# A change to a kernel

A Trainium2 kernel in raw Bass. Each change is traced through the code before it is run; then its result is given, and at the end why.

## The inputs

From the reference program:

~~~python
kernel_name = 'mk_prb_d2_jaxref_r8_e3fe69'
~~~

The reference program's inputs, by name, type and shape:

~~~text
L0_attn_x: float32 [8, 512, 128]
L0_attn_Wqkv: float32 [384, 128]
L0_attn_bqkv: float32 [384]
L0_attn_gq: float32 [128]
L0_attn_gk: float32 [128]
L0_attn_Wout: float32 [128, 128]
L0_attn_bout: float32 [128]
L0_attn_gout: float32 [128]
L0_ffn_weight: float32 [128, 128]
L0_ffn_bias: float32 [128]
L1_attn_key: float32 [256, 2, 128]
L1_attn_value: float32 [256, 2, 128]
L1_attn_mag_q: float32 []
L1_attn_dir_q: float32 [128, 128]
L1_attn_A_q: float32 [8, 128]
L1_attn_B_q: float32 [128, 8]
L1_attn_bias_q: float32 [128]
L1_attn_mag_v: float32 []
L1_attn_dir_v: float32 [128, 128]
L1_attn_A_v: float32 [8, 128]
L1_attn_B_v: float32 [128, 8]
L1_attn_bias_v: float32 [128]
L1_attn_k_w: float32 [128, 128]
L1_attn_k_b: float32 [128]
L1_attn_out_w: float32 [128, 128]
L1_attn_out_b: float32 [128]
L1_ffn_w_gate: float32 [16, 128]
L1_ffn_w1_e: float32 [16, 64, 128]
L1_ffn_w3_e: float32 [16, 64, 128]
L1_ffn_w2_e: float32 [16, 128, 64]
L1_ffn_w1_s: float32 [128, 128]
L1_ffn_w3_s: float32 [128, 128]
L1_ffn_w2_s: float32 [128, 128]
~~~

## The kernel

This version passes the check below. Parts that the changes do not touch are left out, as marked.

~~~python
from contextlib import ExitStack
import numpy as np
import concourse.bass as bass
from concourse import mybir
ALU = mybir.AluOpType
ACT = mybir.ActivationFunctionType
AX_X = mybir.AxisListType.X
F32 = mybir.dt.float32
F32R = mybir.dt.float32r
I32 = mybir.dt.int32
P = 128
NB, L, D = 8, 512, 128
NJ = L // P
NT = NB * NJ
H, HD = 16, 8
# ... lines 16 to 19 left out
NE, EF = 16, 64
NG, EG = 4, NE // 4
TOPG, TOPK = 2, 4
NH = NT // 2
NPAIR = 6
NS = NE * EF // P + 1
FW = NS * P
QKV = 3 * D
QKVG = QKV + NE
# ... lines 29 to 33 left out
SCALE = HD ** -0.5
NSLOT = 2 * NJ
TH = NB // 2
NBIAS = QKV + 2 * D + QKVG
NROOT = 5 * NJ
NPART = (NS - 1) // 2
# ... lines 40 to 42 left out
def build(nc, d, out):
    with ExitStack() as ctx:
        def sb(name, shape, dt=F32):
            return ctx.enter_context(nc.sbuf_tensor(name, shape, dt))
        early = ctx.enter_context(ExitStack())
        def sba(name, shape, dt=F32):
            return early.enter_context(nc.sbuf_tensor(name, shape, dt))
        def bank(name):
            return ctx.enter_context(nc.psum_tensor(name, [P, 512], F32))
        def sem(name):
            return ctx.enter_context(nc.semaphore(name))
        def bc(ap, axis, n):
            ap = ap.unsqueeze(axis)
            shape = list(ap.shape)
            shape[axis] = n
            return ap.to_broadcast(shape)
        def f32(ap):
            return ap.bitcast(F32)
        def after(eng, s, n):
            if isinstance(n, int) and n <= 0:
                return
            eng.wait_ge(s, n)
        x = sb("x", [P, NB, NJ, D])
        ident = sb("ident", [P, P])
        qkv2 = sb("qkv2", [P, NB, NJ, QKVG])
        xT_hi = sb("xT_hi", [P, NB, NJ, P], F32R)
        xT_lo = sb("xT_lo", [P, NB, NJ, P], F32R)
        w1_hi = sb("w1_hi", [P, FW], F32R)
        w1_lo = sb("w1_lo", [P, FW], F32R)
        w3_hi = sb("w3_hi", [P, FW], F32R)
        w3_lo = sb("w3_lo", [P, FW], F32R)
# ... lines 74 to 80 stand in the diff
        rope_a = sba("rope_a", [P, NJ, 2 * D])
        rope_b = sba("rope_b", [P, NJ, 2 * D])
# ... lines 83 to 109 left out
        vu_n = sba("vu_n", [P, 4, 2])
        w_l1 = sba("w_l1", [P, QKVG])
        wl1_hi = sba("wl1_hi", [P, QKVG], F32R)
        wl1_lo = sba("wl1_lo", [P, QKVG], F32R)
# ... lines 114 to 127 left out
        vk_bd = sba("vk_bd", [P, D + H])
        den = sba("den", [P, 2, NJ, H])
# ... lines 130 to 135 stand in the diff
        table = nc.dram_tensor("comb_table", (NE, 2, NJ, TH, P), F32).ap()
        def tiles(b):
            return b[:, :].rearrange("p (j f) -> p j f", j=NJ)
# ... lines 139 to 146 left out
        ld_w3 = sem("ld_w3")
        ld_w2 = sem("ld_w2")
        comb_kept = sem("comb_kept")
# ... lines 150 to 165 left out
        wl1_scaled = sem("wl1_scaled")
        wl1_hi_ready = sem("wl1_hi_ready")
        wl1_ready = sem("wl1_ready")
        w1_hi_ready = sem("w1_hi_ready")
        w1_ready = sem("w1_ready")
        w3_hi_ready = sem("w3_hi_ready")
        w3_ready = sem("w3_ready")
        stats1_ready, stats2_ready = sem("stats1_ready"), sem("stats2_ready")
# ... lines 174 to 177 left out
        LNV, RSQ = 2, 5
# ... lines 179 to 210 left out
        xn2T_hi = sem("xn2T_hi")
        xn2T_lo = sem("xn2T_lo")
# ... lines 213 to 246 stand in the diff
        r_sig = sem("r_sig")
        r_step = sem("r_step")
        comb_ready = sem("comb_ready")
        combT_ps = sem("combT_ps")
        combT_ready = sem("combT_ready")
        g_ps = sem("g_ps")
        u_ps = sem("u_ps")
        sg_ready = sem("sg_ready")
        sgc_ready = sem("sgc_ready")
        hid_ready = sem("hid_ready")
        y_ps = sem("y_ps")
        yT_ready = sem("yT_ready")
        qk_prod = sem("qk_prod")
        qk_red = sem("qk_red")
        s_max = sem("s_max")
        s_sub = sem("s_sub")
        p_ready = sem("p_ready")
        pv_prod = sem("pv_prod")
        pv_red = sem("pv_red")
        p_sum = sem("p_sum")
        att_ready = sem("att_ready")
        attT_ps = sem("attT_ps")
        attT_ready = sem("attT_ready")
        yback_ps = sem("yback_ps")
        fin_ready = sem("fin_ready")
        fin_free = sem("fin_free")
        stored = sem("stored")
        STEPS = NB + 4
# ... lines 275 to 278 left out
        def run(i, k, part):
            c = chunk(i, k)
            if c is not None:
                part(c)
# ... lines 283 to 295 left out
        def pipeline(eng, step, last_step=None):
            for i in range(STEPS - 1):
                step(i)
            (last_step or step)(STEPS - 1)
        def at(i, n):
            return isinstance(i, int) and i == n
        def after_first(i):
            return not isinstance(i, int) or i > 0
        def before_last(i):
# ... lines 305 to 323 stand in the diff
            eng.sem_inc(waited[eng.engine], 1)
        block = ctx.enter_context(nc.Block())
        @block.sync
        def _(sp):
            xv = d["x"].rearrange("b (j p) f -> p b j f", p=P)
            sp.dma_start(x[:, 0], xv[:, 0]).then_inc(ld_x[0], 16)
            sp.dma_start(wqkv[:, :], d["wqkvT"]).then_inc(ld_w0, 16)
            sp.dma_start(rope_c[:, :, 0, :], d["c_cos"]).then_inc(ld_rope, 16)
            sp.dma_start(x[:, 1], xv[:, 1]).then_inc(ld_x[1], 16)
            sp.wait_ge(ld_w0, 48)
# ... lines 334 to 339 stand in the diff
            sp.dma_start(bout2[:, :], d["bout2"].rearrange("(p a) -> p a", a=1)).then_inc(ld_w2, 16)
            sp.sem_inc(fin_free, 2)
            ov = out.rearrange("b (j p) f -> p b j f", p=P)
            def keep_comb(half):
                sp.wait_ge(combT_ready, half + 1)
                settle(sp)
                for k in range(2):
                    for b in range(2):
                        sp.dma_start(table[:, half, :, 2 * k + b, :].rearrange("e j p -> j e p"),
                                     combT[NJ * NE * b:NJ * NE * (b + 1), half, k, :]).then_inc(comb_kept, 16)
            def spread(n, q):
                if n == NSLOT:
                    return
# ... lines 353 to 374 stand in the diff
            keep_comb(0)
# ... lines 376 to 392 stand in the diff
            act.dma_start(wd[:, :], d["w_ffn"]).then_inc(ld_w0, 16)
            act.dma_start(b_sel[:, :], d["c_bsel"]).then_inc(ld_const, 16)
            act.dma_start(ident[:, :], d["c_ident"]).then_inc(ld_const, 16)
# ... lines 396 to 399 left out
            def evac(dst, src, wait, free, signal, count=1):
                act.wait_ge(*wait)
                for f in free:
                    after(act, *f)
                act.activation(dst, src, ACT.Copy).then_inc(signal, count)
# ... lines 405 to 414 left out
            def vu_norm():
                act.wait_ge(vu_norm_ps, 1)
                act.activation(vu_n[:, 0, :], T1[:, 0:2], ACT.Sqrt).then_inc(vu_root, 1)
            def high_part(dst, src, *ready):
                act.wait_ge(*ready[:2])
                act.activation(dst, src, ACT.Copy).then_inc(ready[2], 1)
            def weights_of_step(i):
                if at(i, 2):
                    vu_squares()
                if at(i, 3):
# ... lines 425 to 436 stand in the diff
                                       scale=root[:, 4, k * NJ + j:k * NJ + j + 1])
                return a
            def xn_tiles(c):
                after(act, mx_y, c - 1)
# ... lines 441 to 454 left out
            def qkv_tile(j):
                def part(c):
# ... lines 457 to 463 left out
                    act.activation(v_ext[:, j, 0:D], q[:, 2 * D:QKV], ACT.Copy).then_inc(qkv_act, 1)
# ... lines 465 to 470 left out
                a.then_inc(out_sq, 1)
            def l1_tile(j):
# ... lines 473 to 478 stand in the diff
                act.activation(root[:, 1, :], root[:, 0, :], ACT.Sqrt).then_inc(rooted, 1)
            def step(i):
# ... lines 481 to 493 left out
                run(i, 1, qkv_tile(1))
# ... lines 495 to 504 stand in the diff
                run(i, 2, out_squares)
                run(i, 4, l1_tile(1))
                run_end(i, 4, l1_tile(2))
# ... lines 508 to 521 stand in the diff
                l1_tile(1)(NB - 2)
                act.wait_ge(rsqrt_step, RSQ * (i + 1))
                xn2_tiles(0)(NB - 1)
                xn2_tiles(1)(NB - 1)
# ... lines 526 to 567 stand in the diff
            pool.memset(v_ext[:, :, D:D + H], 1.0).then_inc(ones_set, 1)
            pool.memset(f32(bias2[:, :]), 0.0).then_inc(bias_zeroed, 1)
            at = 0
            for name, w in (("bqkv", QKV), ("bout", D), ("bffn", D)):
                pool.dma_start(b_raw[:, at:at + w], d[name].partition_broadcast(2)).then_inc(ld_bias, 16)
                at += w
            pool.dma_start(b_raw[:, at:at + QKVG], d["bl1"].partition_broadcast(2)).then_inc(ld_bias, 16)
# ... lines 575 to 601 left out
            def rope_add(c):
                after(pool, feat_ready, c)
                after(pool, qfT_ps, c)
                for h in range(2):
                    js = slice(2 * h, 2 * h + 2)
                    pool.wait_ge(qkv_rope, NJ * c + 2 * h + 2)
                    pool.tensor_tensor(rope_ab[:, js].rearrange("p j n f -> p j (n f)"), rope_a[:, js, :],
                                       rope_b[:, js, :], ALU.add).then_inc(rope_sum, 1)
            def residual(c):
# ... lines 611 to 621 stand in the diff
                settle(pool)
                pool.tensor_tensor(prod_qk[:, t % 2], bc(qkv2[:, TH * half + t, j, 0:D], 1, NB),
                                   qkv2[:, :, j, D:2 * D], ALU.mult).then_inc(qk_prod, 1)
            def products_pv(n, j):
                pool.wait_ge(p_ready, n + 1)
                for t in range(TH):
# ... lines 628 to 630 left out
                    pool.tensor_tensor(
                        prod_pv[:, t % 2].rearrange("p (h e) b -> p b h e", e=HD),
                        bc(prob[:, t].rearrange("p h b -> p b h"), 3, HD),
                        qkv2[:, :, j, 2 * D:QKV].rearrange("p b (h e) -> p b h e", e=HD),
                        ALU.mult).then_inc(pv_prod, 1)
# ... lines 636 to 665 stand in the diff
                for j in range(n):
                    t = pe.transpose(bank_[0:rows, j * P:(j + 1) * P], src(j), ident[:, :])
                t.then_inc(signal, 1)
            def mm(o, lhsT, rhs, start, stop):
                return pe.matmul(o, lhsT, rhs, start=start, stop=stop)
# ... lines 671 to 748 left out
            def l1_tile(j):
                def part(c):
# ... lines 751 to 753 left out
                    if at(c, 0) and j == 0:
                        pe.wait_ge(wl1_ready, 1)
                    if isinstance(c, int) and c >= LAST_L1:
                        pe.wait_ge(l1_kept, max(NJ * c + j - 2, NJ * LAST_L1))
                        pe.wait_ge(qkv_act, NT)
                    elif j > 0:
                        pe.wait_ge(l1_kept, NJ * c + j)
                    mm(q[:, 0:QKVG], ones2[:, :], bias_l1, True, False)
                    mm(q[:, 0:QKVG], xT_hi[:, c, j, :], wl1_hi[:, :], False, False)
# ... lines 763 to 768 stand in the diff
                run(i, 2, xd_transposes)
                run_next(i, 5, l1_tile(2))
                run(i, 1, qkv_tile(0))
                run(i, 2, qf_transposes)
                run_next(i, 5, l1_tile(3))
# ... lines 774 to 779 left out
                run(i, 2, attn_transposes(i))
# ... lines 781 to 786 stand in the diff
                    weights_l1()
                if at(i, 2):
                    vu_norm()
# ... lines 790 to 801 stand in the diff
            UB = (T0, T1)
            def down(n, s):
                pe.wait_ge(hid_ready, NS * n + s + 1)
                if s == 0:
                    after(pe, yT_ready, n)
                mm(VK[:, :], w2[:, s, :], hid[:, s % 3, :], s == 0, s == NS - 1).then_inc(y_ps, 1)
# ... lines 808 to 858 stand in the diff
            def stats(k, signal):
                def part(c):
                    if k == 0 and isinstance(c, int):
# ... lines 862 to 866 left out
                    t.then_inc(signal, 1)
                return part
            def ln_values(i):
# ... lines 870 to 878 left out
            def rms_values(i):
                run(i, 1, lambda c: dve.wait_ge(qkv_act, NJ * c + NJ))
                run(i, 2, lambda c: dve.wait_ge(out_sq, c + 1))
                V.tensor_scalar(root[:, 0, 2 * NJ:NROOT], ss[:, :], 1.0 / D, RMS_EPS, ALU.mult, ALU.add)\
                    .then_inc(rms_value, 1)
            def rsqrt(i):
                at = RSQ * i
# ... lines 886 to 938 left out
            def vu_sum():
                dve.wait_ge(vu_ps, 1)
                dve.wait_ge(ld_dora, 160)
                for n in range(2):
                    V.tensor_tensor(w_l1[:, 2 * n * D:(2 * n + 1) * D], dir2[:, n, :], ND0[:, n * D:(n + 1) * D],
                                    ALU.add).then_inc(vu_ready, 1)
# ... lines 945 to 956 left out
            def low_part(dst, src, hi, hi_ready, ready):
                dve.wait_ge(hi_ready, 1)
                V.tensor_tensor(dst, src, f32(hi), ALU.subtract).then_inc(ready, 1)
# ... lines 960 to 1000 left out
            def features(c):
# ... lines 1002 to 1005 left out
            def head_blocks(c):
                dve.wait_ge(vk_ps, c + 1)
                V.tensor_tensor(vk_bd[:, :], VK[:, 0:D + H], headmask[:, :], ALU.mult).then_inc(vk_ready, 1)
            def attention(c):
# ... lines 1010 to 1020 left out
            def projection_scaled(c):
# ... lines 1022 to 1026 left out
            def plus_ffn(c):
                dve.wait_ge(proj_scaled, c + 1)
                dve.wait_ge(ffn_ps, c + 1)
                V.tensor_tensor(l0_sum[:, :, :], l0_sum[:, :, :], tiles(ND1), ALU.add).then_inc(l0_ready, 1)
            def xn2T_lo_part(c):
# ... lines 1032 to 1097 stand in the diff
                r_done[0] += 1
            def routed():
# ... lines 1100 to 1104 left out
            def route_pairs(h):
                dve.wait_ge(r_sig, h + 1)
                s4 = by_group(scores_of(h))
                V.tensor_tensor(pairs[:, :, 0:3], s4[:, :, 0:3], s4[:, :, 1:4], ALU.add)
                V.tensor_tensor(pairs[:, :, 3:5], s4[:, :, 0:2], s4[:, :, 2:4], ALU.add)
                step_of(V.tensor_tensor(pairs[:, :, 5:6], s4[:, :, 0:1], s4[:, :, 3:4], ALU.add))
            def route_groups(h):
                routed()
                if h == 0:
                    V.memset(above[:, :, :, :], 0.0)
                step_of(V.tensor_reduce(gs[:, :], pairs[:, :, :], AX_X, ALU.max))
            def route_above(h):
# ... lines 1117 to 1125 left out
            def route_limits(h):
                routed()
                step_of(V.tensor_reduce(rank[:, :], above[:, :, :, :].rearrange("p t g f -> p (t g) f"), AX_X, ALU.add))
                routed()
                step_of(V.tensor_scalar(limit[:, :], rank[:, :], -3.0, 3.0 * TOPG - 1.0, ALU.mult, ALU.add))
            def route_masked(h):
                routed()
                step_of(V.tensor_tensor(by_group(masked[:, :, :]), by_group(scores_of(h)), bc(limit[:, :], 2, EG),
                                        ALU.min))
            def route_top(h):
                routed()
                for t in range(NH):
                    m = V.max(top[:, t, :], masked[:, t, :])
                step_of(m)
                routed()
                step_of(V.memset(top[:, :, TOPK:8], NONE))
            def route_chosen(h, part):
                if part == 0:
                    routed()
                for t in range(NH // 2 * part, NH // 2 * part + NH // 2):
                    m = V.match_replace(chosen[:, t, :], top[:, t, :], masked[:, t, :], MARK)
                if part == 1:
                    step_of(m)
            def route_weights(h):
                routed()
                step_of(V.scalar_tensor_tensor(wsel[:, :, :], chosen[:, :, :], MARK, scores_of(h), ALU.is_equal,
                                               ALU.mult))
            def route_sums(h):
                routed()
                step_of(V.tensor_reduce(wsum[:, 0, :], wsel[:, :, :], AX_X, ALU.add))
            def route_parts(h):
                routed()
                step_of(V.tensor_scalar(wsum[:, 1, :], wsum[:, 0, :], ROUTE_EPS, None, ALU.add))
                routed()
                step_of(V.reciprocal(wsum[:, 2, :], wsum[:, 1, :]))
            def route_comb(h):
# ... lines 1162 to 1186 stand in the diff
                    dve.wait_ge(sg_ready, NS * n + s + 1)
                    if s % 2 == 0:
                        dve.wait_ge(ld_cw[s // 2], 32 * (n + 1))
                    V.tensor_tensor(sgc[:, k, :], SB[k][:, :], cw[:, s // 2, s % 2, :], ALU.mult)\
                        .then_inc(sgc_ready, 1)
            def hidden(n, s, k):
                if s < NS - 1:
                    dve.wait_ge(sgc_ready, (NS - 1) * n + s + 1)
                else:
                    dve.wait_ge(sg_ready, NS * n + s + 1)
                dve.wait_ge(u_ps, NS * n + s + 1)
                after(dve, y_ps, NS * n + s - 2)
# ... lines 1199 to 1232 stand in the diff
    angle = np.outer(np.arange(L, dtype=f), inv_freq).astype(f).astype(np.float64)
    lay = lambda a: np.ascontiguousarray(np.tile(a, (1, H)).reshape(NJ, P, D).transpose(1, 0, 2)).astype(f)
    cos = np.repeat(np.cos(angle), 2, axis=1)
    sin = np.stack([-np.sin(angle), np.sin(angle)], axis=-1).reshape(L, HD)
    hs = np.kron(np.eye(H), np.ones((HD, 1))).astype(f)
# ... lines 1238 to 1276 left out
~~~

## The check

Each version is built for the chip and then run in the instruction-level simulator with its race detector on. The run must end, and the outputs must be finite and agree with the reference within bounds. A version can fail by a data race, a semaphore race, a deadlock, NaN or inf, wrong values, a read of memory that it has not written, or a refusal by the build. The simulator fills memory that was never written with NaN and refuses most reads of bytes that still belong to an earlier tile. The race detector takes semaphore waits and drains, with what follows from them, as order. Queue order serves between TensorE's matmuls and transposes, except in the row-tile case below; on another engine it does not order a compute instruction's write after an earlier compute instruction's read, whatever the distance. It also counts as data races, when nothing orders them, two engines on one PSUM bank and 32-partition quadrant, reads included; two matmuls from different row tiles of one tiling mode into one bank and quadrant; and two Pool instructions in which different Q7 cores both read or both write the same 16 partitions, the cores being counted from each operand's start partition. A wait on an engine's compute instruction covers its earlier compute instructions. Most reads of SBUF or PSUM bytes last written under another tensor's name are refused, padding included.

## Change 1, to the kernel above

~~~diff
--- before.py
+++ after.py
@@ -74,7 +74,6 @@
         w2 = sb("w2", [P, NS, D])
         wout2 = sb("wout2", [P, D])
         bout2 = sb("bout2", [P, 1])
-        wraw = sb("wraw", [P, FW])
         rope_c = sba("rope_c", [P, NJ, 2, D])
         rope_s = sba("rope_s", [P, NJ, 2, D])
         wqkv = sba("wqkv", [P, QKV])
@@ -130,6 +129,8 @@
         attn = sba("attn", [P, NJ, D])
         attnT = sba("attnT", [P, NJ, P])
         l0_sum = sba("l0_sum", [P, NJ, D])
+        wraw = sba("wraw", [P, FW])
+        w3raw = sba("w3raw", [P, FW])
         T0, T1, Q0, Q1, VK, ND0, ND1, Q2 = (
             bank(n) for n in ("T0", "T1", "Q0", "Q1", "VK", "ND0", "ND1", "Q2"))
         QB = (Q0, Q1)
@@ -213,34 +214,30 @@
         l1_ps = sem("l1_ps")
         l1_kept = sem("l1_kept")
         early.close()
-        routing = ctx.enter_context(ExitStack())
-        def sbr(name, shape, dt=F32):
-            return routing.enter_context(nc.sbuf_tensor(name, shape, dt))
-        sc = sbr("sc", [P, NT, NE])
-        pairs = sbr("pairs", [P, NH * NG, NPAIR])
-        gs = sbr("gs", [P, NH * NG])
-        above = sbr("above", [P, NH, NG, NG])
-        rank = sbr("rank", [P, NH * NG])
-        limit = sbr("limit", [P, NH * NG])
-        masked = sbr("masked", [P, NH, NE])
-        top = sbr("top", [P, NH, 8])
-        chosen = sbr("chosen", [P, NH, NE])
-        wsel = sbr("wsel", [P, NH, NE])
-        wsum = sbr("wsum", [P, 3, NH])
-        comb = sbr("comb", [P, NT, NE])
-        routing.close()
+        sc = sb("sc", [P, NT, NE])
+        pairs = sb("pairs", [P, NH * NG, NPAIR])
+        gs = sb("gs", [P, NH * NG])
+        above = sb("above", [P, NH, NG, NG])
+        rank = sb("rank", [P, NH * NG])
+        limit = sb("limit", [P, NH * NG])
+        masked = sb("masked", [P, NH, NE])
+        top = sb("top", [P, NH, 8])
+        chosen = sb("chosen", [P, NH, NE])
+        wsel = sb("wsel", [P, NH, NE])
+        wsum = sb("wsum", [P, 3, NH])
+        comb = sb("comb", [P, NT, NE])
+        combT = sb("combT", [P, 2, 2, P])
+        cw = sb("cw", [P, NPART, 2, TH * P])
+        prod_qk = sb("prod_qk", [P, 2, NB, D])
         prod_pv = sb("prod_pv", [P, 2, D, NB])
         psum_p = sb("psum_p", [P, 2, TH, H])
         att = sb("att", [P, TH, D])
         attT = sb("attT", [P, TH, P])
-        yT = sb("yT", [P, TH, P])
+        yT = sb("yT", [P, 2, TH, P])
         fin = sb("fin", [P, 2, TH, D])
         sg = sb("sg", [P, 512])
         sgc = sb("sgc", [P, 2, 512])
         hid = sb("hid", [P, 3, 512])
-        cw = sb("cw", [P, NPART, 2, TH * P])
-        combT = sb("combT", [P, 2, 2, P])
-        prod_qk = sb("prod_qk", [P, 2, NB, D])
         scr = sb("scr", [P, 2, TH, H, NB])
         smax = sb("smax", [P, TH, H])
         prob = sb("prob", [P, TH, H, NB])
@@ -305,19 +302,19 @@
             return not isinstance(i, int) or i < STEPS - 1
         def upto(c):
             return min(c, NB) if isinstance(c, int) else c
-        def slots(eng, slot):
-            for n in range(NSLOT):
-                slot(n, n // 2, n % 2)
         SB = (ND0, ND1)
-        COMB_AT = 1
+        NSLICE = NSLOT * NS
+        BASE = (5, 14, 23, 31, 40, 48, 57, 65)
+        LAST = BASE[NSLOT - 1] + 15
+        COMB_AT = BASE[0] + 15
         def comb_bank(h):
             return (T0, Q2)[h]
-        def side(half, s):
-            return (half + s) % 2
-        def follow(n, j, half):
-            if isinstance(n, int) and n == NSLOT - 1:
-                return None
-            return (j, 1) if half == 0 else (j + 1, 0)
+        def side(n, s):
+            return (n + s) % 2
+        def place(n):
+            return n % NJ, n // NJ
+        def units(k):
+            return [(u, k - BASE[u]) for u in range(NSLOT)]
         def blocks(t):
             return t[:, :, :].rearrange("p j (g f) -> p (j g) f", f=MXB)
         def settle(eng):
@@ -334,6 +331,8 @@
             sp.dma_start(x[:, 2:NB], xv[:, 2:NB]).then_inc(ld_x[2], 16)
             sp.dma_start(wraw[:, 0:FW - P], d["w1T"]).then_inc(ld_w1, 16)
             sp.dma_start(wraw[:, FW - P:FW], d["w1sT"]).then_inc(ld_w1, 16)
+            sp.dma_start(w3raw[:, 0:FW - P], d["w3T"]).then_inc(ld_w3, 16)
+            sp.dma_start(w3raw[:, FW - P:FW], d["w3sT"]).then_inc(ld_w3, 16)
             sp.dma_start(w2[:, 0:NS - 1, :], d["w2T"].rearrange("(s p) h -> p s h", p=P)).then_inc(ld_w2, 16)
             sp.dma_start(w2[:, NS - 1, :], d["w2sT"]).then_inc(ld_w2, 16)
             sp.dma_start(wout2[:, :], d["wout2T"]).then_inc(ld_w2, 16)
@@ -353,22 +352,26 @@
                 after(sp, sgc_ready, (NS - 1) * (n - 1) + 2 * q + 2)
                 settle(sp)
                 for r in range(2):
-                    src = table[4 * q + r:4 * q + r + 3:2, n % 2, n // 2].rearrange("s b p -> s (b p)")
+                    j, half = place(n)
+                    src = table[4 * q + r:4 * q + r + 3:2, half, j].rearrange("s b p -> s (b p)")
                     sp.dma_start(cw[64 * r:64 * r + 64, q], src.partition_broadcast(64)).then_inc(ld_cw[q], 16)
-            def slot(n, j, half):
+            def slot(n):
+                if n == NJ - 1:
+                    keep_comb(1)
+                    sp.wait_ge(comb_kept, 128)
                 spread(n + 1, 0)
+                if n > 1:
+                    store(n - 2)
                 spread(n + 1, 1)
-                if n > 0:
-                    store(n - 1)
                 spread(n + 1, 2)
-                if n > 0:
-                    stored_of(n - 1)
+                if n > 1:
+                    stored_of(n - 2)
                 spread(n + 1, 3)
             def store(n):
                 sp.wait_ge(fin_ready, n + 1)
                 settle(sp)
-                half = n % 2
-                sp.dma_start(ov[:, TH * half:TH * half + TH, n // 2, :], fin[:, half]).then_inc(stored, 16)
+                j, half = place(n)
+                sp.dma_start(ov[:, TH * half:TH * half + TH, j, :], fin[:, n % 2]).then_inc(stored, 16)
             def stored_of(n):
                 sp.wait_ge(stored, 16 * n + 16)
                 sp.sem_inc(fin_free, 1)
@@ -376,17 +379,17 @@
             sp.wait_ge(comb_kept, 64)
             for q in range(NPART):
                 spread(0, q)
-            keep_comb(1)
-            sp.wait_ge(comb_kept, 128)
-            slots(sp, slot)
-            store(NSLOT - 1)
-            stored_of(NSLOT - 1)
+            for n in range(NSLOT):
+                slot(n)
+            for n in range(NSLOT - 2, NSLOT):
+                store(n)
+                stored_of(n)
         def exp_of(act):
-            def run(n, half):
+            def run(n):
                 act.wait_ge(s_sub, n + 1)
                 after(act, pv_prod, TH * n)
                 after(act, p_sum, 2 * n)
-                act.activation(prob[:, :, :, :], scr[:, half], ACT.Exp, scale=SCALE).then_inc(p_ready, 1)
+                act.activation(prob[:, :, :, :], scr[:, n % 2], ACT.Exp, scale=SCALE).then_inc(p_ready, 1)
             return run
         @block.scalar
         def _(act):
@@ -425,12 +428,10 @@
                     vu_norm()
                 if at(i, 4):
                     high_part(wl1_hi[:, :], w_l1[:, :], wl1_scaled, 1, wl1_hi_ready)
-                if at(i, STEPS - 3):
+                if at(i, 2):
                     high_part(w1_hi[:, :], wraw[:, :], ld_w1, 32, w1_hi_ready)
-            def load_w3():
-                act.wait_ge(w1_ready, 1)
-                act.dma_start(wraw[:, 0:FW - P], d["w3T"]).then_inc(ld_w3, 16)
-                act.dma_start(wraw[:, FW - P:FW], d["w3sT"]).then_inc(ld_w3, 16)
+                if at(i, 3):
+                    high_part(w3_hi[:, :], w3raw[:, :], ld_w3, 32, w3_hi_ready)
             def normalise_tiles(dst, src, k, which):
                 for j in which:
                     a = act.activation(dst[:, j, :], src[:, j, :], ACT.Identity, bias=shift[:, k, j:j + 1],
@@ -473,6 +474,12 @@
                 def part(c):
                     evac(qkv2[:, c, j, :], l1_bank(c, j)[:, 0:QKVG], (l1_ps, NJ * c + j + 1), [], l1_kept)
                 return part
+            def sigmoid(h):
+                act.wait_ge(l1_kept, NH * (h + 1))
+                b = slice(TH * h, TH * h + TH)
+                act.activation(sc[:, NH * h:NH * h + NH, :],
+                               qkv2[:, b, :, QKV:QKVG].rearrange("p b j e -> p (b j) e"),
+                               ACT.Sigmoid).then_inc(r_sig, 1)
             def norms_rooted(i):
                 act.wait_ge(ln_value, LNV * (i + 1))
                 act.wait_ge(rms_value, i + 1)
@@ -495,10 +502,12 @@
                 if i > 0:
                     run(i, 0, xn_tiles)
                 run(i, 4, xn2T_hi_evac)
+                if at(i, STEPS - 3):
+                    sigmoid(0)
+                    act.activation(vu_n[:, 0, :], vu_n[:, 0, :], ACT.Sqrt)
                 run(i, 1, qkv_tile(2))
                 run(i, 2, attnT_evac)
                 if i == STEPS - 2:
-                    high_part(w3_hi[:, :], wraw[:, :], ld_w3, 32, w3_hi_ready)
                     return
                 run(i, 1, qkv_tile(3))
                 run(i, 4, l1_tile(0))
@@ -508,14 +517,10 @@
                 run_end(i, 4, l1_tile(3))
                 if at(i, 1):
                     evac(wdT[:, :], ND1[:, 0:P], (wdT_ps, 1), [], wdT_ready)
-                if at(i, STEPS - 3):
-                    load_w3()
-            def sigmoid(h):
-                act.wait_ge(l1_kept, NH * (h + 1))
-                b = slice(TH * h, TH * h + TH)
-                act.activation(sc[:, NH * h:NH * h + NH, :],
-                               qkv2[:, b, :, QKV:QKVG].rearrange("p b j e -> p (b j) e"),
-                               ACT.Sigmoid).then_inc(r_sig, 1)
+            def combT_evac(h):
+                act.wait_ge(combT_ps, h + 1)
+                act.activation(combT[:, h], comb_bank(h)[:, 0:2 * P].rearrange("p (k f) -> p k f", k=2), ACT.Copy)\
+                    .then_inc(combT_ready, 1)
             def last_step(i):
                 norms_rooted(i)
                 l1_tile(0)(NB - 2)
@@ -526,42 +531,45 @@
                 l1_tile(2)(NB - 2)
                 l1_tile(3)(NB - 2)
                 xn2T_hi_evac(NB - 1)
-                sigmoid(0)
-                for j in range(NJ):
-                    l1_tile(j)(NB - 1)
+                l1_tile(0)(NB - 1)
+                l1_tile(1)(NB - 1)
+                combT_evac(0)
+                l1_tile(2)(NB - 1)
+                l1_tile(3)(NB - 1)
             weights_l0()
             pipeline(act, step, last_step)
             sigmoid(1)
             exp_done = exp_of(act)
-            def combT_evac(h):
-                act.wait_ge(combT_ps, h + 1)
-                act.activation(combT[:, h], comb_bank(h)[:, 0:2 * P].rearrange("p (k f) -> p k f", k=2), ACT.Copy)\
-                    .then_inc(combT_ready, 1)
-            combT_evac(0)
-            def slot(n, j, half):
-                for s in range(NS):
-                    act.wait_ge(g_ps, NS * n + s + 1)
-                    if s >= 2:
-                        act.wait_ge(sgc_ready, (NS - 1) * n + s - 1)
-                    else:
-                        after(act, hid_ready, NS * n + s - 1)
-                    gated = SB[side(half, s)] if s < NS - 1 else sg
-                    act.activation(gated[:, :], QB[side(half, s)][:, :], ACT.Silu).then_inc(sg_ready, 1)
-                    if n == 0 and s == COMB_AT:
-                        combT_evac(1)
-                    if s == 1:
-                        exp_done(n, half)
-                        yT_evac(n)
-                    if s == 8:
-                        evac(attT[:, :, :], tiles(Q2), (attT_ps, n + 1), [], attT_ready)
+            def gate(n, s):
+                act.wait_ge(g_ps, NS * n + s + 1)
+                if s >= 2:
+                    act.wait_ge(sgc_ready, (NS - 1) * n + s - 1)
+                else:
+                    after(act, hid_ready, NS * n + s - 1)
+                gated = SB[side(n, s)] if s < NS - 1 else sg
+                act.activation(gated[:, :], QB[side(n, s)][:, :], ACT.Silu).then_inc(sg_ready, 1)
+            def attT_evac(u):
+                evac(attT[:, :, :], tiles(Q2), (attT_ps, u + 1), [(yback_ps, u)], attT_ready)
             def yT_evac(n):
-                if isinstance(n, int) and n == 0:
+                if n == 0:
                     return
                 act.wait_ge(y_ps, NS * n)
-                act.activation(yT[:, :, :], tiles(VK), ACT.Identity, bias=bout2[:, 0:1]).then_inc(yT_ready, 1)
+                after(act, yback_ps, n - 2)
+                act.activation(yT[:, (n - 1) % 2], tiles(VK), ACT.Identity, bias=bout2[:, 0:1]).then_inc(yT_ready, 1)
             act.wait_ge(ld_w2, 64)
-            slots(act, slot)
-            yT_evac(NSLOT)
+            for k in range(LAST):
+                n, s = divmod(k, NS)
+                if k < NSLICE:
+                    gate(n, s)
+                for u, p in units(k):
+                    if p == 1:
+                        exp_done(u)
+                    if p == 8:
+                        attT_evac(u)
+                if k == COMB_AT:
+                    combT_evac(1)
+                if s == 1 and n <= NSLOT:
+                    yT_evac(n)
         @block.gpsimd
         def _(pool):
             pool.memset(ones_raw[:, :], 1.0).then_inc(ones_set, 1)
@@ -611,11 +619,18 @@
                 pool.wait_ge(l0_ready, c + 1)
                 settle(pool)
                 pool.tensor_tensor(x[:, c], x[:, c], l0_sum[:, :, :], ALU.add).then_inc(x1_ready, 1)
+            def low_part(dst, src, hi, hi_ready, ready):
+                pool.wait_ge(hi_ready, 1)
+                pool.tensor_tensor(dst, src, f32(hi), ALU.subtract).then_inc(ready, 1)
             def step(i):
                 run(i, 1, mx_over_scale)
                 run(i, 3, residual)
                 run(i, 1, mx_round)
                 run(i, 1, rope_add)
+                if i == 2:
+                    low_part(w1_lo[:, :], wraw[:, :], w1_hi[:, :], w1_hi_ready, w1_ready)
+                if i == 3:
+                    low_part(w3_lo[:, :], w3raw[:, :], w3_hi[:, :], w3_hi_ready, w3_ready)
             pipeline(pool, step)
             def product_qk(n, t, j, half):
                 after(pool, qk_red, TH * n + t - 1)
@@ -636,30 +651,29 @@
             pool.wait_ge(l1_kept, NT)
             for t in range(TH):
                 product_qk(0, t, 0, 0)
-            pool.wait_ge(comb_ready, 2)
             def normalise(n):
                 pool.wait_ge(p_sum, 2 * n + 2)
                 pool.wait_ge(pv_red, TH * n + TH)
                 heads = lambda a: a[:, :, :].rearrange("p t (h e) -> p t h e", e=HD)
                 pool.tensor_tensor(heads(att), heads(att), bc(psum_p[:, 1], 3, HD), ALU.mult)\
                     .then_inc(att_ready, 1)
-            def less_max(n, half):
+            def less_max(n):
                 pool.wait_ge(s_max, n + 1)
-                pool.tensor_tensor(scr[:, half], scr[:, half], bc(smax[:, :, :], 3, NB), ALU.subtract)\
+                pool.tensor_tensor(scr[:, n % 2], scr[:, n % 2], bc(smax[:, :, :], 3, NB), ALU.subtract)\
                     .then_inc(s_sub, 1)
-            def slot(n, j, half):
-                nxt = follow(n, j, half)
+            def unit(n):
                 def next_qk(t):
-                    if nxt is not None:
-                        product_qk(n + 1, t, *nxt)
+                    if n + 1 < NSLOT:
+                        product_qk(n + 1, t, *place(n + 1))
                 next_qk(0)
-                less_max(n, half)
+                less_max(n)
                 next_qk(1)
-                products_pv(n, j)
+                products_pv(n, n % NJ)
                 next_qk(2)
                 next_qk(3)
                 normalise(n)
-            slots(pool, slot)
+            for n in range(NSLOT):
+                unit(n)
         @block.tensor
         def _(pe):
             def transposes(bank_, src, n=NJ, rows=P, signal=None):
@@ -763,6 +777,10 @@
                     mm(q[:, 0:QKVG], xT_hi[:, c, j, :], wl1_lo[:, :], False, False)
                     mm(q[:, 0:QKVG], xT_lo[:, c, j, :], wl1_hi[:, :], False, True).then_inc(l1_ps, 1)
                 return part
+            def comb_transposes(h):
+                pe.wait_ge(comb_ready, h + 1)
+                transposes(comb_bank(h), lambda k: comb[:, NH * h + 2 * NJ * k:NH * h + 2 * NJ * (k + 1), :]
+                           .rearrange("p t e -> p (t e)"), n=2, signal=combT_ps)
             def step(i):
                 run(i, 1, xn_transposes)
                 run(i, 3, ffn_product)
@@ -781,6 +799,8 @@
                 run(i, 4, l1_tile(0))
                 run(i, 2, output_product)
                 run(i, 4, l1_tile(1))
+                if at(i, STEPS - 1):
+                    comb_transposes(0)
                 run_end(i, 4, l1_tile(2))
                 run_end(i, 4, l1_tile(3))
                 if at(i, 1):
@@ -790,12 +810,8 @@
             weights_l0()
             pipeline(pe, step)
             pe.wait_ge(xn2T_lo, NB)
-            def comb_transposes(h):
-                pe.wait_ge(comb_ready, h + 1)
-                transposes(comb_bank(h), lambda k: comb[:, NH * h + 2 * NJ * k:NH * h + 2 * NJ * (k + 1), :]
-                           .rearrange("p t e -> p (t e)"), n=2, signal=combT_ps)
-            comb_transposes(0)
             pe.wait_ge(combT_ready, 1)
+            pe.wait_ge(l1_kept, NT)
             pe.wait_ge(w1_ready, 1)
             pe.wait_ge(w3_ready, 1)
             pe.wait_ge(ld_w2, 64)
@@ -808,51 +824,51 @@
             def down_two_before(n, s):
                 if s >= 2:
                     down(n, s - 2)
-                elif not (isinstance(n, int) and n == 0):
-                    if s == 1:
-                        attention_projection(n - 1)
+                elif n > 0:
                     down(n - 1, NS - 2 + s)
             def attention_transposes(n):
                 pe.wait_ge(att_ready, n + 1)
                 after(pe, fin_ready, n)
                 transposes(Q2, lambda t: att[:, t, :], signal=attT_ps)
-            def attention_projection(n):
+            def output_back(n):
+                pe.wait_ge(yT_ready, n + 1)
                 pe.wait_ge(attT_ready, n + 1)
-                mm(VK[:, :], wout2[:, :], attT[:, :, :].rearrange("p t f -> p (t f)"), False, False)
-            def output_transposes(n):
-                if isinstance(n, int) and n == 0:
-                    return
-                pe.wait_ge(yT_ready, n)
-                pe.wait_ge(attT_ready, n)
-                transposes(Q2, lambda t: yT[:, t, :], signal=yback_ps)
-            def slot(n, j, half):
+                for t in range(TH):
+                    pe.matmul(Q2[:, t * P:(t + 1) * P], yT[:, n % 2, t, :], ident[:, :], is_transpose=True, start=True,
+                              stop=False)
+                    m = mm(Q2[:, t * P:(t + 1) * P], attT[:, t, :], wout2[:, :], False, True)
+                m.then_inc(yback_ps, 1)
+            def gate_and_up(n, s):
+                j, half = place(n)
                 hi = xT_hi[:, TH * half:TH * half + TH, j, :]
                 lo = xT_lo[:, TH * half:TH * half + TH, j, :]
-                for s in range(NS):
-                    w = slice(s * P, (s + 1) * P)
-                    after(pe, sg_ready, NS * n + s - 1)
-                    g = QB[side(half, s)]
-                    mm(g[:, :], w1_hi[:, w], hi, True, False)
-                    mm(g[:, :], w1_hi[:, w], lo, False, False)
-                    mm(g[:, :], w1_lo[:, w], hi, False, True).then_inc(g_ps, 1)
-                    after(pe, hid_ready, NS * n + s - 1)
-                    u = UB[side(half, s)]
-                    mm(u[:, :], w3_hi[:, w], hi, True, False)
-                    mm(u[:, :], w3_hi[:, w], lo, False, False)
-                    mm(u[:, :], w3_lo[:, w], hi, False, True).then_inc(u_ps, 1)
+                w = slice(s * P, (s + 1) * P)
+                after(pe, sg_ready, NS * n + s - 1)
+                g = QB[side(n, s)]
+                mm(g[:, :], w1_hi[:, w], hi, True, False)
+                mm(g[:, :], w1_hi[:, w], lo, False, False)
+                mm(g[:, :], w1_lo[:, w], hi, False, True).then_inc(g_ps, 1)
+                after(pe, hid_ready, NS * n + s - 1)
+                u = UB[side(n, s)]
+                mm(u[:, :], w3_hi[:, w], hi, True, False)
+                mm(u[:, :], w3_hi[:, w], lo, False, False)
+                mm(u[:, :], w3_lo[:, w], hi, False, True).then_inc(u_ps, 1)
+            for k in range(LAST):
+                n, s = divmod(k, NS)
+                if k < NSLICE:
+                    gate_and_up(n, s)
+                if k < NSLICE + 2:
                     down_two_before(n, s)
-                    if n == 0 and s == COMB_AT:
-                        comb_transposes(1)
-                    if s == 3:
-                        output_transposes(n)
-                    if s == NS - 1:
-                        if n == 0:
+                for u, p in units(k):
+                    if p == 11:
+                        output_back(u)
+                    if p == 8:
+                        if u == 1:
                             pe.wait_ge(combT_ready, 2)
-                        attention_transposes(n)
-            slots(pe, slot)
-            for s in range(2):
-                down_two_before(NSLOT, s)
-            output_transposes(NSLOT)
+                        attention_transposes(u)
+                if k == COMB_AT:
+                    pe.wait_ge(fin_ready, 1)
+                    comb_transposes(1)
         @block.vector
         def _(dve):
             V = nc.vector
@@ -1032,66 +1048,6 @@
                 dve.wait_ge(xn2T_hi, c + 1)
                 V.tensor_tensor(xT_lo[:, c], tiles(T1), f32(xT_hi[:, c]), ALU.subtract)\
                     .then_inc(xn2T_lo, 1)
-            def step(i):
-                run(i, 1, mx_maxima)
-                rsqrt(i)
-                if i == 0:
-                    rope_table(1)
-                    rope_table(0)
-                if at(i, STEPS - 1):
-                    low_part(w3_lo[:, :], wraw[:, :], w3_hi[:, :], w3_hi_ready, w3_ready)
-                run(i, 2, features)
-                run(i, 3, projection_scaled)
-                if at(i, 3):
-                    vu_scaled(k_l0)
-                run(i, 1, mx_scales)
-                if at(i, 4):
-                    dve.wait_ge(wl1_scaled, 1)
-                    low_part(wl1_lo[:, :], w_l1[:, :], wl1_hi[:, :], wl1_hi_ready, wl1_ready)
-                run(i, 2, head_blocks)
-                run(i, 3, plus_ffn)
-                if at(i, STEPS - 3):
-                    low_part(w1_lo[:, :], wraw[:, :], w1_hi[:, :], w1_hi_ready, w1_ready)
-                run(i, 1, rope_tile(0))
-                run(i, 1, rope_tile(1))
-                run(i, 1, mx_magic)
-                run(i, 2, attention)
-                run(i, 1, rope_tile(2))
-                run(i, 1, rope_tile(3))
-                run(i, 4, xn2T_lo_part)
-                run(i, -1, stats(0, stats1_ready))
-                run(i, 3, stats(1, stats2_ready))
-                if before_last(i):
-                    ln_values(i)
-                    rms_values(i)
-                if at(i, 1):
-                    vu_sum()
-            def scores(n, t, half):
-                u = TH * n + t
-                dve.wait_ge(qk_prod, u + 1)
-                if t == 0:
-                    after(dve, p_ready, n - 1)
-                V.tensor_reduce(scr[:, half, t].rearrange("p h b -> p b h"), prod_qk[:, t % 2].rearrange("p b (h e) -> p b h e", e=HD), AX_X,
-                                ALU.add).then_inc(qk_red, 1)
-            def row_max(n, half):
-                dve.wait_ge(qk_red, TH * n + TH)
-                V.tensor_reduce(smax[:, :, :], scr[:, half], AX_X, ALU.max)\
-                    .then_inc(s_max, 1)
-            def values(n, t):
-                u = TH * n + t
-                dve.wait_ge(pv_prod, u + 1)
-                if t == 0:
-                    after(dve, attT_ps, n)
-                V.tensor_reduce(att[:, t], prod_pv[:, t % 2], AX_X, ALU.add)\
-                    .then_inc(pv_red, 1)
-            def sum_of_p(n):
-                dve.wait_ge(p_ready, n + 1)
-                after(dve, att_ready, n)
-                V.tensor_reduce(psum_p[:, 0], prob[:, :, :, :], AX_X, ALU.add)\
-                    .then_inc(p_sum, 1)
-            def over_sum(n):
-                dve.wait_ge(p_sum, 2 * n + 1)
-                V.reciprocal(psum_p[:, 1], psum_p[:, 0]).then_inc(p_sum, 1)
             r_done = [0]
             def step_of(ins):
                 ins.then_inc(r_step, 1)
@@ -1162,25 +1118,80 @@
                 routed()
                 V.tensor_tensor(comb[:, NH * h:NH * h + NH, :], wsel[:, :, :], bc(wsum[:, 2, :], 2, NE), ALU.mult)\
                     .then_inc(comb_ready, 1)
+            def step(i):
+                run(i, 1, mx_maxima)
+                rsqrt(i)
+                if i == 0:
+                    rope_table(1)
+                    rope_table(0)
+                run(i, 2, features)
+                run(i, 3, projection_scaled)
+                if at(i, 3):
+                    vu_scaled(k_l0)
+                run(i, 1, mx_scales)
+                if at(i, 4):
+                    dve.wait_ge(wl1_scaled, 1)
+                    low_part(wl1_lo[:, :], w_l1[:, :], wl1_hi[:, :], wl1_hi_ready, wl1_ready)
+                run(i, 2, head_blocks)
+                run(i, 3, plus_ffn)
+                if at(i, STEPS - 2):
+                    route_chosen(0, 0)
+                if at(i, STEPS - 1):
+                    route_chosen(0, 1)
+                    route_weights(0)
+                    route_sums(0)
+                    route_parts(0)
+                    route_comb(0)
+                run(i, 1, rope_tile(0))
+                run(i, 1, rope_tile(1))
+                run(i, 1, mx_magic)
+                run(i, 2, attention)
+                run(i, 1, rope_tile(2))
+                run(i, 1, rope_tile(3))
+                run(i, 4, xn2T_lo_part)
+                run(i, -1, stats(0, stats1_ready))
+                run(i, 3, stats(1, stats2_ready))
+                if before_last(i):
+                    ln_values(i)
+                if at(i, STEPS - 3):
+                    route_pairs(0)
+                    route_groups(0)
+                    route_above(0)
+                    route_limits(0)
+                if before_last(i):
+                    rms_values(i)
+                if at(i, STEPS - 3):
+                    route_masked(0)
+                    route_top(0)
+                if at(i, 1):
+                    vu_sum()
+            def scores(n, t):
+                u = TH * n + t
+                dve.wait_ge(qk_prod, u + 1)
+                if t == 0:
+                    after(dve, p_ready, n - 1)
+                V.tensor_reduce(scr[:, n % 2, t].rearrange("p h b -> p b h"), prod_qk[:, t % 2].rearrange("p b (h e) -> p b h e", e=HD), AX_X,
+                                ALU.add).then_inc(qk_red, 1)
+            def row_max(n):
+                dve.wait_ge(qk_red, TH * n + TH)
+                V.tensor_reduce(smax[:, :, :], scr[:, n % 2], AX_X, ALU.max)\
+                    .then_inc(s_max, 1)
+            def values(n, t):
+                u = TH * n + t
+                dve.wait_ge(pv_prod, u + 1)
+                if t == 0:
+                    after(dve, attT_ps, n)
+                V.tensor_reduce(att[:, t], prod_pv[:, t % 2], AX_X, ALU.add)\
+                    .then_inc(pv_red, 1)
+            def sum_of_p(n):
+                dve.wait_ge(p_ready, n + 1)
+                after(dve, att_ready, n)
+                V.tensor_reduce(psum_p[:, 0], prob[:, :, :, :], AX_X, ALU.add)\
+                    .then_inc(p_sum, 1)
+            def over_sum(n):
+                dve.wait_ge(p_sum, 2 * n + 1)
+                V.reciprocal(psum_p[:, 1], psum_p[:, 0]).then_inc(p_sum, 1)
             pipeline(dve, step)
-            for h in range(2):
-                route_pairs(h)
-                route_groups(h)
-                route_above(h)
-                route_limits(h)
-                route_masked(h)
-                route_top(h)
-                route_chosen(h, 0)
-                route_chosen(h, 1)
-                route_weights(h)
-                route_sums(h)
-                route_parts(h)
-                route_comb(h)
-                if h == 0:
-                    scores(0, 0, 0)
-                    scores(0, 1, 0)
-            scores(0, 2, 0)
-            scores(0, 3, 0)
             UB = (T0, T1)
             def weighted(n, s, k):
                 if s < NS - 1:
@@ -1199,34 +1210,58 @@
                 src = sgc[:, k, :] if s < NS - 1 else sg[:, :]
                 V.tensor_tensor(hid[:, s % 3, :], UB[k][:, :], src, ALU.mult)\
                     .then_inc(hid_ready, 1)
-            def residual(n, j, half):
+            def residual(n):
+                j, half = place(n)
                 dve.wait_ge(yback_ps, n + 1)
                 dve.wait_ge(fin_free, n + 1)
-                V.tensor_tensor(fin[:, half], x[:, TH * half:TH * half + TH, j, :], tiles(Q2), ALU.add)\
+                V.tensor_tensor(fin[:, n % 2], x[:, TH * half:TH * half + TH, j, :], tiles(Q2), ALU.add)\
                     .then_inc(fin_ready, 1)
-            def slot(n, j, half):
-                first = isinstance(n, int) and n == 0
-                nxt = follow(n, j, half)
-                before = (n - 1, j, 0) if half else (n - 1, j - 1, 1)
-                for s in range(NS):
-                    if s == 2:
-                        if nxt is not None:
-                            scores(n + 1, 1, nxt[1])
-                        sum_of_p(n)
-                    weighted(n, s, side(half, s))
-                    if s == 0:
-                        row_max(n, half)
-                    if s in (1, 7, 8) and nxt is not None:
-                        scores(n + 1, {1: 0, 7: 2, 8: 3}[s], nxt[1])
-                    if s == 3:
-                        over_sum(n)
-                    if 3 <= s < 3 + TH:
-                        values(n, s - 3)
-                    if s == 4 and not first:
-                        residual(*before)
-                    hidden(n, s, side(half, s))
-            slots(dve, slot)
-            residual(NSLOT - 1, NJ - 1, 1)
+            def attention_of(u, p):
+                first = (-4, -3, -2, -1) if u == 0 else (-8, -7, -2, -1)
+                if p in first:
+                    scores(u, first.index(p))
+                if p == 0:
+                    row_max(u)
+                if p == 2:
+                    sum_of_p(u)
+                if p == 3:
+                    over_sum(u)
+                if 3 <= p < 3 + TH:
+                    values(u, p - 3)
+                if p == 13:
+                    residual(u)
+            def route_second(k):
+                if k == 0:
+                    route_pairs(1)
+                if k == 1:
+                    route_groups(1)
+                if k == 2:
+                    route_above(1)
+                if k == 3:
+                    route_limits(1)
+                if k == 4:
+                    route_masked(1)
+                if k == 5:
+                    route_top(1)
+                if k in (9, 11):
+                    route_chosen(1, (9, 11).index(k))
+                if k == 13:
+                    route_weights(1)
+                if k == 14:
+                    route_sums(1)
+                if k == 15:
+                    route_parts(1)
+                if k == 16:
+                    route_comb(1)
+            for k in range(LAST):
+                n, s = divmod(k, NS)
+                if k < NSLICE:
+                    weighted(n, s, side(n, s))
+                for u, p in units(k):
+                    attention_of(u, p)
+                route_second(k)
+                if k < NSLICE:
+                    hidden(n, s, side(n, s))
 def constants():
     f = np.float32
     inv_freq = (1.0 / f(10000.0) ** (np.arange(0, HD, 2, dtype=f) / f(HD))).astype(f)
~~~

### Trace

**Step 1. Hunks in order.**
- Allocation: `wraw` moves to the early stack and `w3raw` joins it. The routing tensors become permanent, and `combT`, `cw` and `prod_qk` move ahead of `prod_pv`. `yT` gets two slots.
- Constants: `BASE`, `LAST`, `COMB_AT`, `side(n,s)` and `place(n)`, which runs half 0 as units 0-3.
- SP: w3 loads, `keep_comb(1)` in slot 3, stores two units late, `fin[:, n % 2]`.
- ACT: both high parts at steps 2 and 3, `sigmoid(0)` and a Sqrt on `vu_n` at step 9, `combT_evac(0)` inside the last step, one flat loop.
- Pool: low parts; `comb_ready` wait dropped.
- PE: `comb_transposes(0)` inside step 11, projection moved from VK to Q2, flat loop.
- DVE: routing of half 0 in steps 9-11 and of half 1 at k = 0..16; attention offset from gating.

**Step 2. Overlay of early memory.** Offsets are from the early base. Early: `rope_c` 0-4096, `rope_s` to 8192, `wqkv` to 9728, `rope_a` to 13824, `rope_b` to 17920. Late: `sc` to 2048, `pairs` 3584, `gs` 3840, `above` 4864, `rank` 5120, `limit` 5376, `masked` 6400, `top` 6912, `chosen` 7936, `wsel` 8960, `wsum` 9152, `comb` 11200, `combT` 13248, `cw` 29632, `prod_qk` 37824. Does `sc` at step 9 hit live rope tables? `run(i, 1, rope_tile(3))` handles chunk 7 at i = 8, and `ln_values(8)` follows it on DVE. The last ACT step waits `LNV * (i + 1)` = 24, while steps 0..10 give 22, so a prologue supplies 2 and `norms_rooted(9)` waits for `ln_values(8)`. Its call inside `step` is left out; in `last_step` it comes first. DVE's own writes of `pairs` and `above` follow `dve.wait_ge(r_sig, h + 1)`, which carries that order back.

**Step 3. `comb`, `combT` over `rope_a`.** Pool read `rope_a` for chunk 7 at step 8. The stages of chunk 7 at steps 9 and 10 depend on that sum and precede step 11.

**Step 4. `cw` in the last step.** SP may write `cw` once `comb_kept` reaches 64, while PE still runs `l1_tile(2)` and `l1_tile(3)` of chunk 7, reading `wl1_hi`, `wl1_lo`, `ones2` and `bias_l1`. Are those inside 13248-29632? `vu_n`, `w_l1`, `wl1_hi` come after `rope_b` (17920) and the left-out lines. `rope_ab` takes 4096, and `b_raw` and `bias2` 4160 each if early. The deciding lines are left out; no printed line shows an overlap.

**Step 5. `prod_qk` and later tensors.** `pool.wait_ge(l1_kept, NT)` precedes the Pool writes among them and what follows from those. It covers every PE l1 matmul, DVE's `xn2T_lo_part(7)`, and Pool's `residual(7)` through `x1_ready`. The removed `comb_ready` wait guarded routing memory that `prod_pv` no longer shares.

**Step 6. Space.** The late set sums to 77504 bytes; x, ident, qkv2, xT, w1/w3, w2, wout2 and bout2 give about 124448; together about 201952, under 208 KiB. The early total cannot be formed, as much of it is left out.

**Step 7. Weight preparation.** `ld_w3` reaches 32 from two SP loads. ACT waits 32, then signals `w3_hi_ready`; Pool's low part waits on that, so it also follows the loads. Pool operands are all SBUF. PE still waits `w1_ready` and `w3_ready`. The Sqrt on `vu_n` reads what ACT wrote near step 3; no late tensor written by step 9 reaches it.

**Step 8. Last pipeline step.** DVE computes `comb` before `xn2T_lo_part(7)` and needs only r_sig 1. `sigmoid(0)` wants 16 kept tiles; chunk 3 was kept by step 8. PE order is l1(7,0), l1(7,1), comb transposes, l1(7,2), l1(7,3); ACT order matches. l1(7,2) waits l1_kept 28, already met by chunk 6. Could T0 be an l1 bank? The old `comb_transposes(0)` wrote T0 with no wait reaching tiles 29-31, so the passing version excludes that. Any earlier T0 reader on DVE would be covered by `comb_ready`. The old order through `sigmoid(1)` is replaced by `pe.wait_ge(l1_kept, NT)`.

**Step 9. Flat loop, first unit.** BASE[0] = 5: scores at k = 1..4, row max 5, exp 6, sum 7, reciprocal 8, values 8-11. Pool needs qk_red 3, s_max 1, qk_red 4, p_ready 1, then pv_red. `product_qk(1,2)` needs qk_red 5, from `scores(1,0)` at k = 6, and `product_qk(1,3)` needs 6, at k = 7. `normalise(0)` follows pv_red 4 at k = 11; PE transposes at 13, ACT evacuates at 13. yT 0 is made at k = 10 after y_ps 9. `output_back(0)` is at 16 and `residual(0)` at 18. No cycle.

**Step 10. Gap of 8, and the end.** Units 2 and 3 start at 23 and 31. At k = 31 `row_max(2)` runs before nothing it depends on later: `scores(3,0)` was listed as p = -8, which is k = 23. There `row_max(2)` and `scores(3,0)` share k, in that order, and Pool issues `product_qk(3,0)` before `less_max(2)`. `scores(3,1)` at 24 follows s_max 3. `smax` reuse is covered because product (n+1,1) comes after `less_max(n)`. Unit 7 starts at 65: output_back at 76 after yT at 73, residual at 78, inside LAST = 80. `down` runs to k = 73.

**Step 11. Correction of step 10.** `row_max(2)` is at k = 23, not 31; the rest of that step stands.

**Step 12. Q2.** att transposes(1) at k = 22 wait fin_ready 1 and combT_ready 2. The comb transposes at k = 20 wait fin_ready 1 (k = 18) and comb_ready 2 (k = 16). `output_back` waits attT_ready, so ACT has left Q2. Does its sum survive? Each fp32 transpose with start=True clears the bank's bits and sets its 128 columns; the Trainium skill's PSUM page says an fp32 transpose sets bits and that clearing leaves data. The following start=False matmul adds on the same columns, and the next t clears only bits of finished columns. `attT.T @ wout2` is the transpose of the old product, so orientation matches.

**Step 13. Reuse.** `yT` slot waits yback_ps n-2; `attT` waits yback_ps u. `sgc` slot 7→0 is covered by the gate's hid_ready wait. `side` equals the parity of 9n+s. `route_weights(1)` over `wsel` follows `ld_cw[0]`, which follows `route_comb(0)`. VK restarts after yT_ready n.

**Step 14. SP.** `keep_comb(1)` in slot 3 precedes spread(4), the first unit of half 1; combT_ready 2 arrives at k = 20. `stored_of(n-2)` lands near 9n+5 (23 for n = 2), before residual(n) at 36; at n = 7, 68 against 78. One store is in flight at a time, so waits on `stored` stay exact. The tail stores 6 and 7.

**Step 15. Weighing.** No printed line yields a fault. The riskiest access is the `cw` load during the last l1 tiles, resting on left-out offsets; next is the transpose-plus-matmul group in Q2, which the fp32 transpose rule supports. For `sc` over `rope_c`, `act.wait_ge(ln_value, LNV * (i + 1))` closes it. The forecast is a pass.

Verdict before the run: it passes the check (chance of passing: 75 in 100).

### Result

The version passed the check.

## Why change 1 passed

A near version failed with a data race:

~~~text
PsumBankConflict: PSUM bank conflict (core 0): PE WRITE(Q2) and the earlier Activation READ(Q2) both use PSUM bank 7, partitions 0-31, and nothing orders them: the earlier instruction is Activation instruction #322 and engine PE is only synchronized with Activation instructions through #321.
Prior Instruction I-796 : ACT Activation wait:S[combT_ps]>=2 out=[dt.float32@combT_set+256:[[512, 128], [1, 256]]] in=[dt.float32@Q2_set:[[512, 128], [1, 256]], 0, 1, 0] func=ActivationFunctionType.Copy  update:S[combT_ready]++1
[cut]
~~~

From that version to this one:

~~~diff
--- before.py
+++ after.py
@@ -864,6 +864,9 @@
                         output_back(u)
                     if p == 8:
+                        if u == 1:
+                            pe.wait_ge(combT_ready, 2)
                         attention_transposes(u)
                 if k == COMB_AT:
+                    pe.wait_ge(fin_ready, 1)
                     comb_transposes(1)
         @block.vector
~~~

The exposed place is bank Q2, which now carries the half 1 comb transposes between two attention units. PE writes them at `COMB_AT` = 20. ACT reads them in `combT_evac(1)`, issued after `gate` of k = 20. Unit 1 starts at 14, so PE writes Q2 again in `attention_transposes(1)` at k = 22. By then PE has `sg_ready` 21, the Silu of k = 20, which is the ACT instruction just before that read. `att_ready` 2 and `fin_ready` 1 do not cover it.

In this version `pe.wait_ge(combT_ready, 2)` under `if u == 1` orders the read first. The near version lacks it: its message names the Activation read of Q2 as #322, with `wait:S[combT_ps]>=2` and an update of `combT_ready`, and says PE is synchronized only through #321. The PE write is not printed, but after `comb_transposes(1)` the next PE write of Q2 in the code is `attention_transposes(1)` at k = 22, where `sg_ready` 21 reaches exactly the Silu before the read.

The other added line, `pe.wait_ge(fin_ready, 1)`, states the order after `residual(0)` at k = 18. The code already gives it: `gate_and_up` at k = 20 waits `hid_ready` 19, from `hidden` of k = 18, issued after that residual. Removing it alone was not run.

The deciding rule is in the message and the PSUM page: two engines on one bank and quadrant must be ordered, reads included.

On a chip. No chip run of this version is shown, and a pass in the simulator leaves that open.

The trace in hindsight. The forecast was right. Step 12 decided it: it placed the transposes of unit 1 at k = 22 behind `combT_ready` 2 and the comb transposes at k = 20. It did not show that nothing else covers the ACT read. Step 10's "At k = 31 `row_max(2)`" is false, as step 11 says: it is k = 23. Step 14's "at n = 7, 68 against 78" is false: `spread(8, q)` returns at once, so `stored_of(5)` follows `spread(7, 3)`, whose wait is `sgc_ready` 56, met near k = 61; the residual at 78 stands. Step 4 (the `cw` overlay) and the early total in step 6 rested on left-out lines, and step 8 closed T0 partly by the passing version. The pass settles the doubts of steps 4 and 8 for the simulator only.

To carry over. When a one-off transfer through a PSUM bank is moved into a loop that reuses the bank, check that the next write is ordered after the evacuation itself; a semaphore from the evacuating engine's preceding instruction falls one short.
